# A change to a kernel

A Trainium2 kernel in Tile for eight cores. Each change is traced through the code before it is run; then its result is given, and at the end why.

## The inputs

From the reference program:

~~~python
kernel_name = 'mk_adaln_d2_jaxref_r4_b434e5'
~~~

The reference program's inputs, by name, type and shape, before any split over the cores:

~~~text
L0_attn_hidden_states: bfloat16 [4, 1024, 256]
L0_attn_Wq: bfloat16 [256, 256]
L0_attn_Wk_down: bfloat16 [64, 256]
L0_attn_Wv_down: bfloat16 [64, 256]
L0_attn_q_to_latent: bfloat16 [16, 16, 64]
L0_attn_v_up: bfloat16 [16, 64, 16]
L0_attn_Wout: bfloat16 [256, 256]
L0_ffn_Wr: bfloat16 [256, 16]
L0_ffn_br: bfloat16 [16]
L0_ffn_W1: bfloat16 [16, 256, 256]
L0_ffn_b1: bfloat16 [16, 256]
L0_ffn_g1: bfloat16 [16, 256]
L0_ffn_be1: bfloat16 [16, 256]
L0_ffn_W2: bfloat16 [16, 256, 256]
L0_ffn_b2: bfloat16 [16, 256]
L0_c: bfloat16 [4, 256]
L0_wmod: bfloat16 [256, 1536]
L1_attn_w_qkv: bfloat16 [768, 256]
L1_attn_w_proj: bfloat16 [256, 256]
L1_attn_b_proj: bfloat16 [256]
L1_attn_w_dwc: bfloat16 [256, 3]
L1_attn_b_dwc: bfloat16 [256]
L1_ffn_router_w: bfloat16 [256, 8]
L1_ffn_router_b: bfloat16 [8]
L1_ffn_expert_w: bfloat16 [8, 256, 256]
L1_ffn_expert_b: bfloat16 [8, 256]
L1_c: bfloat16 [4, 256]
L1_wmod: bfloat16 [256, 1536]
~~~

## The kernel

This version passes the check below. Parts that the changes do not touch are left out, as marked.

~~~python
import contextlib
import numpy as np
import ml_dtypes
import concourse.bass as bass
from concourse import mybir
from concourse.kernels.custom_comms.mesh import tile_mesh_allgather_device
BF = mybir.dt.bfloat16
F32 = mybir.dt.float32
I32 = mybir.dt.int32
ACTF = mybir.ActivationFunctionType
ALU = mybir.AluOpType
AX = mybir.AxisListType
# ... lines 13 to 37 left out
        for hq in range(4):
# ... lines 39 to 41 left out
def kernel(tc, ins, outs):
    nc = tc.nc
    out = outs[0]
    V, A, G, PE, SY = nc.vector, nc.scalar, nc.gpsimd, nc.tensor, nc.sync
# ... lines 46 to 52 left out
    with contextlib.ExitStack() as es:
        W = es.enter_context(tc.tile_pool(name="w", bufs=1))
        S = es.enter_context(tc.tile_pool(name="s", bufs=3))
        PS = es.enter_context(tc.tile_pool(name="ps", bufs=2, space=bass.MemoryType.PSUM))
        def pbig():
            return PS.tile([128, 2, 512], F32, name="pbig", tag="big", bufs=2)
        def pmid(name="pmid"):
            return PS.tile([128, 512], F32, name=name, tag="mid", bufs=2)
        def pacc(name="pacc"):
            return PS.tile([128, 512], F32, name=name, tag="acc", bufs=2)
        def bfv(ps):
            return ps.bitcast(BF)
# ... lines 65 to 74 left out
        A.dma_start(out=com[:, 0:456], in_=com_d[:, 0:456])
        load_wmod(A, 0, 0, 512)
        ident = com[:, 0:128]
        upper = com[:, 128:256]
        hmask = com[:, 256:264]
        iota1 = com[:, 264:328]
        ones = com[:, 328:456]
        denp = com[:, 456:584].rearrange("p (q x) -> p q x", q=4)
        bcsel = com[:, 584:1096].rearrange("p (q x) -> p q x", q=4)
        hid = ins["L0_attn_hidden_states"][0].rearrange("(j t c p) e -> c t p j e", t=2, c=2, p=64)
        xo = W.tile([128, 4, 256], BF, name="xo")
# ... lines 86 to 92 left out
        A.dma_start(out=wk_nat[0:64, :], in_=ins["L0_attn_Wk_down"][:, :])
        A.dma_start(out=wk_nat[64:128, :], in_=ins["L0_attn_Wk_down"][:, :])
        wq_nat = W.tile([128, 2, 256], BF, name="wq_nat")
        A.dma_start(out=wq_nat[:], in_=ins["L0_attn_Wq"][:, :].rearrange("(c p) e -> p c e", p=128))
        q2l = W.tile([128, 2, 64], BF, name="q2l")
        A.dma_start(out=q2l[:], in_=ins["L0_attn_q_to_latent"][:, :, :].rearrange("(c h) d l -> (h d) c l", c=2))
# ... lines 99 to 104 left out
        wout_nat = W.tile([128, 2, 256], BF, name="wout_nat")
        SY.dma_start(out=wout_nat[:], in_=ins["L0_attn_Wout"][:, :].rearrange("(c p) e -> p c e", p=128))
        wr = W.tile([128, 2, 16], BF, name="wr")
        SY.dma_start(out=wr[:], in_=ins["L0_ffn_Wr"][:, :].rearrange("(c p) e -> p c e", p=128))
        brow = W.tile([128, 16], BF, name="brow")
# ... lines 110 to 130 left out
        wp_nat = W.tile([128, 2, 256], BF, name="wp_nat")
        SY.dma_start(out=wp_nat[:], in_=ins["L1_attn_w_proj"][:, :].rearrange("(c p) e -> p c e", p=128))
        bprow = W.tile([1, 256], BF, name="bprow")
        SY.dma_start(out=bprow[:], in_=ins["L1_attn_b_proj"][:].unsqueeze(0))
# ... lines 135 to 141 left out
        SY.dma_start(out=rbrow[:], in_=ins["L1_ffn_router_b"][:].unsqueeze(0))
# ... lines 143 to 151 left out
        G.memset(mhalf[:], -0.5)
        sel16 = W.tile([128, 16, 64], BF, name="sel16")
        iotaE = W.tile([128, 64, 16], BF, name="iotaE")
        def layernorm(xs, n, tag):
            st = S.tile([128, n, 6], F32, name="st" + tag, tag="st%d" % n)
            mv = S.tile([128, n, 2], F32, name="mv" + tag, tag="mv%d" % n)
            rs = S.tile([128, n], F32, name="rs" + tag, tag="rs%d" % n)
            for i, x in enumerate(xs):
                V.bn_stats(out=st[:, i, :], in_=x)
                V.bn_aggr(out=mv[:, i, :], in_=st[:, i, :])
            V.tensor_scalar(out=rs[:], in0=mv[:, :, 1], scalar1=1e-5, scalar2=None, op0=ALU.add)
            G.tensor_tensor(out=rs[:], in0=rs[:], in1=mhalf[:, 0:n], op=ALU.pow)
            return mv, rs
        def norm_apply(dst, x, mv, rs, i):
            V.tensor_scalar(out=dst, in0=x, scalar1=mv[:, i, 0:1], scalar2=rs[:, i:i + 1], op0=ALU.subtract, op1=ALU.mult)
        mods = W.tile([128, 2, 6, 2], F32, name="mods")
        sc = W.tile([128, 2, 2], BF, name="sc")
        gmod = W.tile([128, 2, 2, 2], F32, name="gmod")
        gbc = W.tile([128, 2, 256], F32, name="gbc")
        def silu_c(ly):
            th = S.tile([128, 2], F32, name="th")
            A.activation(out=th[:], in_=cT[:, ly, :], func=ACTF.Tanh, scale=0.5)
            V.tensor_scalar(out=th[:], in0=th[:], scalar1=1.0, scalar2=0.5, op0=ALU.add, op1=ALU.mult)
            V.tensor_tensor(out=sc[:, ly, :], in0=th[:], in1=cT[:, ly, :], op=ALU.mult)
        def mod_cols(ly, ks):
            pm = pmid("modp")
            for k in ks:
                for cc in range(2):
                    col = 2 * k + cc
                    for kc in range(2):
                        PE.matmul(pm[:, col:col + 1], lhsT=wmod[:, ly, kc, col * 128:(col + 1) * 128],
                                  rhs=sc[:, ly, kc:kc + 1], start=(kc == 0), stop=(kc == 1))
            k0 = ks[0]
            V.tensor_copy(out=mods[:, ly, k0:k0 + len(ks), :].rearrange("p a b -> p (a b)"), in_=pm[:, 2 * k0:2 * (k0 + len(ks))])
# ... lines 186 to 192 stand in the diff
            V.tensor_scalar(out=sg[:], in0=src, scalar1=0.0, scalar2=2.0, op0=ALU.is_ge, op1=ALU.mult)
# ... lines 194 to 212 stand in the diff
        AT = AT_cm.__enter__()
        hT = AT.tile([128, 2, 8, 2, 64], BF, name="hT")
        def ln0(j):
            mv, rs = layernorm([xo[:, j, :], xt[:, j, :]], 2, "a")
            pt_ = pmid("tp")
            tv = bfv(pt_)[:, 0:512].rearrange("p (c o x) -> p c o x", c=2, o=2)
            for o, src in enumerate((xo, xt)):
                xn = S.tile([128, 256], BF, name="xn0", bufs=4)
                norm_apply(xn[:], src[:, j, :], mv, rs, o)
                for cc in range(2):
                    PE.transpose(tv[:, cc, o, :], xn[:, cc * 128:(cc + 1) * 128], ident)
            for cc in range(2):
                A.activation(out=hT[:, cc, 2 * j:2 * j + 2, :, :].rearrange("p a o x -> p o a x"),
                             in_=tv[:, cc].rearrange("p o (a x) -> p o a x", a=2),
                             func=ACTF.Identity, scale=mods[:, 0, 1, cc:cc + 1], bias=mods[:, 0, 0, cc:cc + 1])
        ln0(0)
        bd = AT.tile([128, 2, 8, 64], BF, name="bd", tag="bdwos")
        for hc in range(2):
            G.tensor_tensor(out=bd[:, hc], in0=q2l[:, hc:hc + 1, :].to_broadcast([128, 8, 64]),
                            in1=hmask.unsqueeze(2).to_broadcast([128, 8, 64]), op=ALU.mult)
        wkT = AT.tile([128, 2, 128], BF, name="wkT")
        pk = pmid("pk")
        for cc in range(2):
            PE.transpose(bfv(pk)[:, cc * 128:(cc + 1) * 128], wk_nat[:, cc * 128:(cc + 1) * 128], ident)
        V.tensor_scalar(out=wkT[:], in0=bfv(pk)[:, 0:256].rearrange("p (a b) -> p a b", a=2), scalar1=0.125,
                        scalar2=None, op0=ALU.mult)
        wql = AT.tile([128, 2, 1024], BF, name="wql", tag="wqlpw")
        for hc in range(2):
            pw = pbig()
            for cc in range(2):
                PE.matmul(pw[:, cc, :], lhsT=wq_nat[:, hc, cc * 128:(cc + 1) * 128], rhs=bd[:, hc].rearrange("p a b -> p (a b)"),
                          start=True, stop=True)
                if cc == 0:
                    A.copy(out=wql[:, cc, hc * 512:(hc + 1) * 512], in_=pw[:, cc, :])
                else:
                    V.tensor_copy(out=wql[:, cc, hc * 512:(hc + 1) * 512], in_=pw[:, cc, :])
        wv = AT.tile([128, 2, 256], BF, name="wv")
        pv = pmid("pv")
        for cc in range(2):
            PE.matmul(pv[:, cc * 256:(cc + 1) * 256], lhsT=wv_nat[:, cc * 128:(cc + 1) * 128],
                      rhs=vup[:].rearrange("p a b -> p (a b)"), start=True, stop=True)
        A.copy(out=wv[:].rearrange("p a b -> p (a b)"), in_=pv[:])
        for j in range(1, 4):
            ln0(j)
        kT = AT.tile([128, 8, 128], BF, name="kT")
        qT = AT.tile([128, 8, 512], BF, name="qT")
        vv = AT.tile([128, 8, 16, 32], BF, name="vv")
        G.memset(vv[:, :, :, 16:32], 0.0)
        def make_k(half):
            pk2 = pmid("pk2")
            for cc in range(2):
                PE.matmul(pk2[:], lhsT=wkT[:, cc, :], rhs=hT[:, cc, 4 * half:4 * half + 4].rearrange("p a b c -> p (a b c)"),
                          start=(cc == 0), stop=(cc == 1))
            V.tensor_copy(out=kT[:, 4 * half:4 * half + 4, :].rearrange("p a b -> p (a b)"), in_=pk2[:])
        def make_q(hp, eng):
            pq = pmid("pq")
            for cc in range(2):
                PE.matmul(pq[:].rearrange("p (a b) -> p a b", a=8), lhsT=wql[:, cc, hp * 128:(hp + 1) * 128],
                          rhs=hT[:, cc, :, 0, :], start=(cc == 0), stop=(cc == 1))
            if eng is A:
                A.copy(out=qT[:, hp, :], in_=pq[:])
            else:
                V.tensor_copy(out=qT[:, hp, :], in_=pq[:])
        def make_v(k, eng):
            pvv = pmid("pvv")
            for kk in range(2):
                for cc in range(2):
                    PE.matmul(pvv[:, kk * 256:(kk + 1) * 256], lhsT=hT[:, cc, k + kk].rearrange("p a b -> p (a b)"),
                              rhs=wv[:, cc, :], start=(cc == 0), stop=(cc == 1))
            o_ = vv[:, k:k + 2, :, 0:16]
            i_ = pvv[:].rearrange("p (k a b) -> p k a b", k=2, a=16)
            if eng is A:
# ... lines 285 to 343 stand in the diff
                    for k in blocks:
                        items.append((hp, k, 64 if k == nb - 1 else 128))
                chunks, cur, used = [], [], 0
                for it in items:
                    if used + it[2] > 512:
                        chunks.append(cur)
                        cur, used = [], 0
# ... lines 351 to 358 stand in the diff
                        for hh in range(2):
                            PE.matmul(st[:, hh, n:n + w_], lhsT=kT[64 * hh:64 * hh + 64, k, :],
                                      rhs=qT[64 * hh:64 * hh + 64, 2 * q + hp, 128 * j + 128 - w_:128 * j + 128],
                                      start=True, stop=True)
                        place[(hp, k)] = pos + n
                        n += w_
                    last_exp[0] = A.activation(out=pt_[:, :, pos:pos + n], in_=st[:, :, 0:n], func=ACTF.Exp)
                    for hp, k, w_ in ch:
                        if k == nb - 1:
                            o_ = place[(hp, nb - 2)]
                            wv_ = pt_[:, :, o_:o_ + 256].rearrange("p a (w x) -> p a w x", x=128)[:, :, :, 0:64]
# ... lines 370 to 431 stand in the diff
            PE.matmul(pcs[:, 16:32], lhsT=upper, rhs=sel[:, 1, :], start=False, stop=True)
            dd = S.tile([128, 2], F32, name="dd", bufs=2)
            V.tensor_tensor(out=dd[:], in0=m8[:, :, 0], in1=m8[:, :, 1], op=ALU.subtract)
            tau = S.tile([128, 2], F32, name="tau", bufs=2)
            A.activation(out=tau[:], in_=dd[:], func=ACTF.Tanh, scale=0.5)
            V.scalar_tensor_tensor(out=pmv[:, g], in0=pcs[:, 0:32].rearrange("p (t e) -> p t e", t=2), scalar=1.0, in1=sel[:],
                                   op0=ALU.add, op1=ALU.mult)
            Pm = F.tile([128, 2, 64, 16], BF, name="Pm", bufs=1)
# ... lines 440 to 445 stand in the diff
                    pg = pmid("pg")
                    for t in range(2):
                        PE.matmul(pg[:], lhsT=xn2[:, t, cc * 128:(cc + 1) * 128],
                                  rhs=Pm[:, t, :, 8 * half:8 * half + 8].rearrange("p s e -> p e s"), start=(t == 0), stop=(t == 1))
                    src = pg[:].rearrange("p (a b) -> p a b", a=8)
                    if g == 0 or cc == 0:
                        V.tensor_scalar(out=xg[:, cc, 8 * half:8 * half + 8, :], in0=src, scalar1=mods[:, 0, 4, cc:cc + 1],
                                        scalar2=mods[:, 0, 3, cc:cc + 1], op0=ALU.mult, op1=ALU.add)
# ... lines 454 to 459 stand in the diff
                ph = pmid("ph")
                for q in range(2):
                    for ei in range(2):
                        e = 4 * p2 + 2 * q + ei
                        o_ = ph[64 * ei:64 * ei + 64, q * 256:(q + 1) * 256]
                        PE.matmul(o_, lhsT=sel16[:, e, :], rhs=b12[:, 0, :], start=True, stop=False, tile_position=(0, 64 * ei))
                        for cc in range(2):
                            PE.matmul(o_, lhsT=xg[:, cc, e, :], rhs=w1[:, cc, e, :], start=False, stop=(cc == 1),
                                      tile_position=(0, 64 * ei))
                mv, rs = layernorm([ph[:, 0:256], ph[:, 256:512]], 2, "c")
                for q in range(2):
# ... lines 471 to 476 stand in the diff
                V.tensor_scalar(out=w2g[:], in0=tau[:], scalar1=-0.5, scalar2=0.5, op0=ALU.mult, op1=ALU.add)
                eq1 = S.tile([128, 2, 16], F32, name="eq1", bufs=2)
                V.tensor_tensor(out=eq1[:], in0=lg[:], in1=m8[:, :, 0:1].to_broadcast([128, 2, 16]), op=ALU.is_ge)
                V.tensor_tensor(out=eq1[:], in0=eq1[:], in1=tau[:].unsqueeze(2).to_broadcast([128, 2, 16]), op=ALU.mult)
                wgt = S.tile([128, 2, 16], BF, name="wgt", bufs=2)
                wgf = S.tile([128, 2, 16], F32, name="wgf", bufs=2)
                V.tensor_tensor(out=wgf[:], in0=sel[:], in1=w2g[:].unsqueeze(2).to_broadcast([128, 2, 16]), op=ALU.mult)
                V.tensor_tensor(out=wgt[:], in0=wgf[:], in1=eq1[:], op=ALU.add)
            for t in range(2):
                V.tensor_tensor(out=Pw[:, t], in0=Pm[:, t], in1=wgt[:, t:t + 1, :].to_broadcast([128, 64, 16]), op=ALU.mult)
            PT = F.tile([128, 8, 2, 128], BF, name="PT", bufs=2)
            for hf in range(2):
                ptp = pmid("ptp")
                for pr in range(4):
                    for t in range(2):
                        o_ = (pr * 2 + t) * 128
# ... lines 493 to 500 stand in the diff
                pzz = pbig()
                pz = pzz[:, 0, :]
                pzv = pz.rearrange("p (q c x) -> p q c x", q=2, c=2)
                for q in range(2):
                    p_ = 2 * p2 + q
                    for cc in range(2):
                        PE.matmul(pzv[:, q, cc, :], lhsT=b12[:, 2, cc * 128:(cc + 1) * 128],
                                  rhs=sel16[:, 2 * p_:2 * p_ + 2, :].rearrange("p a b -> p (a b)"), start=True, stop=False)
                        PE.matmul(pzv[:, q, cc, :], lhsT=z[:, p_, cc * 128:(cc + 1) * 128], rhs=dr[:, p_, :], start=False, stop=True)
                a = S.tile([128, 2, 2, 2, 64], BF, name="a")
                gl = A.activation(out=a[:].rearrange("p q c e x -> p (q c e x)"), in_=pz, func=ACTF.Gelu)
                after(gl, first_dep)
                for q in range(2):
                    for ei in range(2):
                        e = 4 * p2 + 2 * q + ei
                        o_ = pzz[64 * ei:64 * ei + 64, 1, q * 256:(q + 1) * 256]
                        PE.matmul(o_, lhsT=sel16[:, e, :], rhs=b12[:, 1, :], start=True, stop=False, tile_position=(0, 64 * ei))
                        for cc in range(2):
                            PE.matmul(o_, lhsT=a[:, q, cc, ei, :], rhs=w2[:, cc, e, :], start=False, stop=(cc == 1),
                                      tile_position=(0, 64 * ei))
                ye = S.tile([128, 2, 256], BF, name="ye")
                yef = ye[:].rearrange("p a b -> p (a b)")
                if p2 % 2 == 0 and g == 0:
                    V.tensor_copy(out=yef, in_=pzz[:, 1, :])
                else:
                    A.copy(out=yef, in_=pzz[:, 1, :])
                for q in range(2):
                    for t in range(2):
                        PE.matmul(ya[:, t * 256:(t + 1) * 256], lhsT=PT[:, 2 * p2 + q, t, :], rhs=ye[:, q, :],
                                  start=(p2 == 0 and q == 0 and t == 0), stop=(p2 == 3 and q == 1), skip_group_check=True)
            tmp = S.tile([128, 2, 256], F32, name="ytmp", bufs=2)
# ... lines 532 to 565 stand in the diff
            pbp = pmid("pbp")
            for oc in range(2):
                PE.matmul(pbp[:, oc:oc + 1], lhsT=bprow[:, oc * 128:(oc + 1) * 128], rhs=ones[0:1, 0:1], start=True, stop=True)
# ... lines 569 to 575 stand in the diff
                    PE.matmul(pbb[:, oc * 128:(oc + 1) * 128], lhsT=bdb[:, cc, :], rhs=wpT[:, cc, oc * 128:(oc + 1) * 128],
# ... lines 577 to 590 stand in the diff
        hh1 = F2.tile([128, 2, 512], BF, name="hh1")
        for g in range(2):
            mv, rs = layernorm([x2[:, 2 * g, :], x2[:, 2 * g + 1, :]], 2, "d")
            ptx = pmid("ptx")
            tv = bfv(ptx)[:, 0:512].rearrange("p (c x) -> p c x", c=2)
            for t in range(2):
                xn = S2.tile([128, 256], BF, name="xn3")
                norm_apply(xn[:], x2[:, 2 * g + t, :], mv, rs, t)
                for cc in range(2):
                    PE.transpose(tv[:, cc, 128 * t:128 * t + 128], xn[:, cc * 128:(cc + 1) * 128], ident)
            for cc in range(2):
                A.activation(out=hh1[:, cc, 256 * g:256 * g + 256], in_=tv[:, cc, :], func=ACTF.Identity,
                             scale=mods[:, 1, 1, cc:cc + 1], bias=mods[:, 1, 0, cc:cc + 1])
        halo = F2.tile([128, 2, 2, 8], BF, name="halo")
        V.tensor_copy(out=halo[:], in_=hh1[:].rearrange("p c (w x) -> p c x w", x=64)[:, :, 0:64:63, :])
        halos = F2.tile([128, 8, 32], BF, name="halos")
        tile_mesh_allgather_device(tc, halos[:], halo[:].rearrange("p a b c -> p (a b c)"), "R p f -> S p R f", replica_groups=GROUPS)
        kvp = pacc("kvp")
        for j in range(4):
            pkv = pmid("pkv")
# ... lines 611 to 613 left out
            V.tensor_scalar(out=r[:], in0=pkv[:, 0:256], scalar1=0.0, scalar2=1e-6, op0=ALU.max, op1=ALU.add)
            r2 = S2.tile([128, 256], F32, name="rk2", tag="f256b")
            A.activation(out=r2[:], in_=r[:], func=ACTF.Square)
            k3 = S2.tile([128, 256], F32, name="k3", tag="f256c")
            V.tensor_tensor(out=k3[:], in0=r[:], in1=r2[:], op=ALU.mult)
            ks = S.tile([128, 16], F32, name="ks")
            V.tensor_reduce(out=ks[:], in_=k3[:].rearrange("p (a b) -> p a b", a=16), axis=AX.X, op=ALU.add)
            kr = S.tile([128, 16], F32, name="kr")
            V.reciprocal(out=kr[:], in_=ks[:])
            kn = S2.tile([128, 16, 16], BF, name="kn")
            V.tensor_tensor(out=kn[:], in0=k3[:].rearrange("p (a b) -> p a b", a=16),
                            in1=kr[:].unsqueeze(2).to_broadcast([128, 16, 16]), op=ALU.mult)
            v1 = F2.tile([128, 16, 17], BF, name="v1", bufs=4)
            G.memset(v1[:, :, 16:17], 1.0)
            A.copy(out=v1[:, :, 0:16], in_=pkv[:, 256:512].rearrange("p (a b) -> p a b", a=16))
            for hc in range(2):
                PE.matmul(kvp[:, hc * 136:hc * 136 + 136], lhsT=kn[:, hc * 8:hc * 8 + 8, :].rearrange("p a b -> p (a b)"),
                          rhs=v1[:, hc * 8:hc * 8 + 8, :].rearrange("p a b -> p (a b)"),
                          start=(hc == 0 and j == 0), stop=(j == 3), skip_group_check=True)
        kvm = F2.tile([128, 2, 8, 17], F32, name="kvm")
        V.tensor_tensor(out=kvm[:], in0=kvp[:, 0:272].rearrange("p (h a b) -> p h a b", h=2, a=8),
                        in1=hmask.unsqueeze(1).unsqueeze(3).to_broadcast([128, 2, 8, 17]), op=ALU.mult)
        kvc = F2.tile([128, 2, 17], F32, name="kvc")
        V.tensor_reduce(out=kvc[:], in_=kvm[:].rearrange("p h a b -> p h b a"), axis=AX.X, op=ALU.add)
        kvs = F2.tile([128, 8, 34], F32, name="kvs")
        tile_mesh_allgather_device(tc, kvs[:], kvc[:].rearrange("p a b -> p (a b)"), "R p f -> S p R f", replica_groups=GROUPS)
        r3 = F2.tile([128, 2, 528], BF, name="r3")
        for oc in range(2):
            pq = pmid("pq1")
            for cc in range(2):
                PE.matmul(pq[:], lhsT=wqT[:, cc, oc * 128:(oc + 1) * 128], rhs=hh1[:, cc, :], start=(cc == 0), stop=(cc == 1))
            r = S2.tile([128, 512], F32, name="r", tag="f512a", bufs=2)
            V.tensor_scalar(out=r[:], in0=pq[:], scalar1=0.0, scalar2=1e-6, op0=ALU.max, op1=ALU.add)
            r2 = S2.tile([128, 512], F32, name="r2", tag="f512b", bufs=2)
            A.activation(out=r2[:], in_=r[:], func=ACTF.Square)
            V.tensor_tensor(out=r3[:, oc, 0:512], in0=r[:], in1=r2[:], op=ALU.mult)
        hx = F2.tile([128, 2, 16], BF, name="hx")
        V.tensor_copy(out=hx[:].rearrange("p a b -> p (a b)"), in_=halos[:, bass.ds(vpeer, 1), :].rearrange("p a b -> p (a b)"))
        pqx = pmid("pqx")
        for oc in range(2):
# ... lines 654 to 657 left out
        V.tensor_scalar(out=rx[:], in0=pqx[:, 0:32].rearrange("p (a b) -> p a b", a=2), scalar1=0.0, scalar2=1e-6,
                        op0=ALU.max, op1=ALU.add)
        rx2 = S.tile([128, 2, 16], F32, name="rx2")
        V.tensor_tensor(out=rx2[:], in0=rx[:], in1=rx[:], op=ALU.mult)
        V.tensor_tensor(out=r3[:, :, 512:528], in0=rx[:], in1=rx2[:], op=ALU.mult)
        kvt = F2.tile([128, 2, 17], F32, name="kvt")
        V.tensor_tensor(out=kvt[:].rearrange("p a b -> p (a b)"), in0=kvc[:].rearrange("p a b -> p (a b)"),
                        in1=kvs[:, bass.ds(vpeer, 1), :].rearrange("p a b -> p (a b)"), op=ALU.add)
        kvb = F2.tile([128, 2, 8, 17], BF, name="kvb")
        V.tensor_scalar(out=kvt[:, :, 16], in0=kvt[:, :, 16], scalar1=1e-6, scalar2=None, op0=ALU.add)
        V.tensor_tensor(out=kvb[:], in0=kvt[:].unsqueeze(2).to_broadcast([128, 2, 8, 17]),
                        in1=hmask.unsqueeze(1).unsqueeze(3).to_broadcast([128, 2, 8, 17]), op=ALU.mult)
# ... lines 670 to 688 left out
        V.tensor_copy(out=ox[:, :, 0, 0:8], in_=tx[:, :, 0:8])
        V.tensor_copy(out=ox[:, :, 1, 1:9], in_=tx[:, :, 8:16])
        V.tensor_copy(out=oo[:, :, :, 65], in_=ox[:, :, 0, bass.ds(vpar, 8)])
        V.tensor_copy(out=oo[:, :, :, 0], in_=ox[:, :, 1, bass.ds(vpar, 8)])
# ... lines 693 to 699 left out
        for j in range(4):
            py = pmid("py1")
            n_ = 0
# ... lines 703 to 714 left out
        for hf in range(2):
            mv, rs = layernorm([x3[:, 2 * hf, :], x3[:, 2 * hf + 1, :]], 2, "e")
            ptx = pmid("ptx")
# ... lines 718 to 727 left out
            plg = pmid("plg1")
# ... lines 729 to 752 left out
        V.tensor_copy(out=sel8[:], in_=ident[0:8, 0:8].unsqueeze(2).to_broadcast([8, 8, 128]))
        cc_ = es.enter_context(tc.collective(replica_groups=GROUPS, shared_outs=[e_[:] for e_ in every], sems=4))
        for hf in range(2):
# ... lines 756 to 760 left out
            for e2 in range(4):
# ... lines 762 to 770 left out
                for ei in range(2):
                    for t in range(2):
                        for cc in range(2):
                            PE.matmul(yb[:, t * 256:(t + 1) * 256], lhsT=hs[:, ei, cc, t * 128:(t + 1) * 128],
                                      rhs=we[:, cc, 2 * e2 + ei, :], start=False, stop=(e2 == 3 and ei == 1 and cc == 1),
                                      skip_group_check=True)
            tmp = S2.tile([128, 2, 256], F32, name="ytmp", bufs=2)
            for t in range(2):
# ... lines 779 to 781 left out
                inc = cc_.remote_dma_broadcast_einops(every[j][:], ob[:, j, :], remote_sem=cc_.sems[j], repeat="R p f -> S p R f")
# ... lines 783 to 786 left out
~~~

## The check

Each version is built for the chip and then run in the instruction-level simulator with its race detector on. The run must end, and the outputs must be finite and agree with the reference within bounds. A version can fail by a data race, a semaphore race, a deadlock, NaN or inf, wrong values, a read of memory that it has not written, or a refusal by the build. The simulator fills memory that was never written with NaN and refuses most reads of bytes that still belong to an earlier tile. Tile gives a tile its slot at its first write; tiles of one tag take their slots in the order in which the code first writes them, while other ready work may be reordered; a deadlock over slots is found when the kernel is built.

## Change 1, to the kernel above

~~~diff
--- before.py
+++ after.py
@@ -186,7 +186,7 @@
             for k in ks:
                 if k in (1, 4):
                     V.tensor_scalar(out=mods[:, ly, k, :], in0=mods[:, ly, k, :], scalar1=1.0, scalar2=None, op0=ALU.add)
-        def gates(ly):
+        def gate_vec(ly):
             src = mods[:, ly, 2:6:3, :]
             sg = S.tile([128, 2, 2], F32, name="sg")
             ab = S.tile([128, 2, 2], F32, name="ab")
@@ -194,19 +194,22 @@
             V.scalar_tensor_tensor(out=ab[:], in0=sg[:], scalar=-1.0, in1=src, op0=ALU.add, op1=ALU.mult)
             V.tensor_scalar(out=ab[:], in0=ab[:], scalar1=0.25, scalar2=None, op0=ALU.max)
             V.scalar_tensor_tensor(out=gmod[:, ly], in0=sg[:], scalar=-1.0, in1=ab[:], op0=ALU.add, op1=ALU.mult)
+        def gate_rows(ly):
             hi = S.tile([128, 2], BF, name="ghi")
             lo = S.tile([128, 2], F32, name="glo")
             V.tensor_copy(out=hi[:], in_=gmod[:, ly, 1, :])
             V.tensor_tensor(out=lo[:], in0=gmod[:, ly, 1, :], in1=hi[:], op=ALU.subtract)
             dg = S.tile([128, 2, 2, 128], BF, name="dg", bufs=1)
             for cc in range(2):
-                V.tensor_scalar(out=dg[:, 0, cc, :], in0=ident, scalar1=gmod[:, ly, 1, cc:cc + 1], scalar2=None, op0=ALU.mult)
-                V.tensor_scalar(out=dg[:, 1, cc, :], in0=ident, scalar1=lo[:, cc:cc + 1], scalar2=None, op0=ALU.mult)
+                G.tensor_scalar(out=dg[:, 0, cc, :], in0=ident, scalar1=gmod[:, ly, 1, cc:cc + 1], scalar2=None, op0=ALU.mult)
+                G.tensor_scalar(out=dg[:, 1, cc, :], in0=ident, scalar1=lo[:, cc:cc + 1], scalar2=None, op0=ALU.mult)
+            yield 4
             pg = pmid("pgate")
             for cc in range(2):
                 for q in range(2):
                     PE.matmul(pg[:, cc * 128:(cc + 1) * 128], lhsT=ones, rhs=dg[:, q, cc, :], start=(q == 0), stop=(q == 1))
             V.tensor_copy(out=gbc[:, ly, :], in_=pg[:, 0:256])
+            yield 1
         silu_c(0)
         mod_cols(0, (0, 1))
         AT_cm = tc.tile_pool(name="at", bufs=1)
@@ -285,59 +288,124 @@
                 A.copy(out=o_, in_=i_)
             else:
                 V.tensor_copy(out=o_, in_=i_)
-        make_k(0)
-        make_q(0, V)
-        make_q(1, A)
-        make_v(0, V)
-        make_q(2, V)
-        make_q(3, A)
-        make_q(4, V)
-        make_q(5, A)
-        make_q(6, V)
-        make_q(7, A)
-        make_v(2, V)
-        make_k(1)
-        make_v(4, V)
-        make_v(6, V)
-        V.tensor_copy(out=iotaE[:], in_=iota1.unsqueeze(2).to_broadcast([128, 64, 16]))
-        mod_cols(0, (2, 3, 4, 5))
-        gates(0)
         woT = AT.tile([128, 4, 256], BF, name="woT")
-        wos = AT.tile([128, 2, 512], BF, name="wos", tag="bdwos")
-        G.memset(wos[:], 0.0)
-        for ec in range(2):
-            V.tensor_scalar(out=wos[:, ec, :].rearrange("p (a b) -> p a b", b=32)[:, :, 0:16],
-                            in0=wout_nat[:, ec, :].rearrange("p (a b) -> p a b", b=16),
-                            scalar1=gmod[:, 0, 0, ec:ec + 1], scalar2=None, op0=ALU.mult)
-        po = pmid("po")
-        for q in range(4):
+        wrs = W.tile([128, 2, 16], BF, name="wrs")
+        rbias = W.tile([128, 16], F32, name="rbias")
+        def small_weights():
+            mod_cols(0, (2, 3, 4, 5))
+            gate_vec(0)
+            wos = AT.tile([128, 2, 512], BF, name="wos", tag="bdwos")
+            G.memset(wos[:], 0.0)
             for ec in range(2):
-                PE.transpose(bfv(po)[:, q * 256 + ec * 128:q * 256 + (ec + 1) * 128], wos[:, ec, q * 128:(q + 1) * 128], ident)
-        V.tensor_copy(out=woT[:].rearrange("p a b -> p (a b)"), in_=bfv(po)[:, 0:1024])
-        wrs = W.tile([128, 2, 16], BF, name="wrs")
-        for cc in range(2):
-            V.tensor_scalar(out=wrs[:, cc, :], in0=wr[:, cc, :], scalar1=mods[:, 0, 4, cc:cc + 1], scalar2=None, op0=ALU.mult)
-        sbb = W.tile([128, 2, 128], BF, name="sbb")
-        for cc in range(2):
-            V.tensor_scalar(out=sbb[:, cc, :], in0=ones, scalar1=mods[:, 0, 3, cc:cc + 1], scalar2=None, op0=ALU.mult)
-        pbr0 = pmid("pbr0")
-        for cc in range(2):
-            PE.matmul(pbr0[:, 0:16], lhsT=sbb[:, cc, :], rhs=wr[:, cc, :], start=(cc == 0), stop=False)
-        PE.matmul(pbr0[:, 0:16], lhsT=ones, rhs=brow[:], start=False, stop=True)
-        rbias = W.tile([128, 16], F32, name="rbias")
-        V.tensor_copy(out=rbias[:], in_=pbr0[:, 0:16])
-        G.memset(sel16[:], 0.0)
-        V.tensor_copy(out=sel16[0:16], in_=ident[0:16, 0:16].unsqueeze(2).to_broadcast([16, 16, 64]))
+                G.tensor_scalar(out=wos[:, ec, :].rearrange("p (a b) -> p a b", b=32)[:, :, 0:16],
+                                in0=wout_nat[:, ec, :].rearrange("p (a b) -> p a b", b=16),
+                                scalar1=gmod[:, 0, 0, ec:ec + 1], scalar2=None, op0=ALU.mult)
+            G.memset(sel16[:], 0.0)
+            V.tensor_copy(out=sel16[0:16], in_=ident[0:16, 0:16].unsqueeze(2).to_broadcast([16, 16, 64]))
+            for cc in range(2):
+                V.tensor_scalar(out=wrs[:, cc, :], in0=wr[:, cc, :], scalar1=mods[:, 0, 4, cc:cc + 1], scalar2=None, op0=ALU.mult)
+            sbb = W.tile([128, 2, 128], BF, name="sbb")
+            for cc in range(2):
+                G.tensor_scalar(out=sbb[:, cc, :], in0=ones, scalar1=mods[:, 0, 3, cc:cc + 1], scalar2=None, op0=ALU.mult)
+            yield 4
+            po = pmid("po")
+            for q in range(4):
+                for ec in range(2):
+                    PE.transpose(bfv(po)[:, q * 256 + ec * 128:q * 256 + (ec + 1) * 128], wos[:, ec, q * 128:(q + 1) * 128], ident)
+            V.tensor_copy(out=woT[:].rearrange("p a b -> p (a b)"), in_=bfv(po)[:, 0:1024])
+            yield 1
+            pbr0 = pmid("pbr0")
+            for cc in range(2):
+                PE.matmul(pbr0[:, 0:16], lhsT=sbb[:, cc, :], rhs=wr[:, cc, :], start=(cc == 0), stop=False)
+            PE.matmul(pbr0[:, 0:16], lhsT=ones, rhs=brow[:], start=False, stop=True)
+            V.tensor_copy(out=rbias[:], in_=pbr0[:, 0:16])
+            yield 2
+            yield from gate_rows(0)
         x1 = W.tile([128, 4, 256], F32, name="x1")
-        last_exp = [None]
-        def attention(j):
+        xn2s, lgs = {}, {}
+        tasks = []
+        clock = [0, 0]
+        def spawn(gen, delay=0, prio=1):
+            clock[1] += 1
+            tasks.append([clock[0] + delay, prio, clock[1], gen])
+        def run_due(budget):
+            n = 0
+            while True:
+                due = [t for t in tasks if t[0] <= clock[0]]
+                if not due:
+                    return
+                t = min(due, key=lambda t: (t[1], t[2]))
+                if t[1] > 0 and n >= budget:
+                    return
+                n += 1
+                try:
+                    t[0] = clock[0] + next(t[3])
+                except StopIteration:
+                    tasks.remove(t)
+        def unit_av(j, q, pt_, place, av, dn):
             nb = 2 * j + 2
-            ncol = nb * 128 - 64
+            order = [nb - 1] + list(range(nb - 1))
+            for n_, k in enumerate(order):
+                w_ = 64 if k == nb - 1 else 128
+                for part in range(2):
+                    for hp in range(2):
+                        for hh in range(2):
+                            hq = 2 * hp + hh
+                            o_ = place[(hp, k)]
+                            rows = slice(32 * hq, 32 * hq + 32)
+                            PE.matmul(av[rows, q, 128 - w_:128] if part == 0 else dn[rows, 128 - w_:128],
+                                      lhsT=vv[:, k, 4 * q + hq, :] if part == 0 else denp[:, q, :],
+                                      rhs=pt_[:, hh, o_:o_ + w_], start=(n_ == 0 and q == 0),
+                                      stop=(n_ == nb - 1 and (part == 0 or q == 3)),
+                                      skip_group_check=True, tile_position=(0, 32 * hq))
+            if q == 3:
+                spawn(tile_tail(j, av, dn), 2)
+            yield 1
+        def tile_tail(j, av, dn):
+            rec = S.tile([128, 128], BF, name="rec", bufs=2)
+            with nc.allow_low_precision("bf16 reciprocal feeds a bf16 product"):
+                V.reciprocal(out=rec[:], in_=dn[:, 0:128])
+            prb = pmid("prb").rearrange("p (q x) -> p q x", q=4)
+            for q in range(4):
+                PE.matmul(prb[:, q, :], lhsT=bcsel[:, q, :], rhs=rec[:], start=True, stop=True)
             hdT = S.tile([128, 4, 128], BF, name="hdT", bufs=2)
-            av = pacc("av").rearrange("p (q x) -> p q x", q=4)
-            dn = pacc("dnm")
+            osb = S.tile([128, 4, 128], F32, name="osb", bufs=1)
+            if j == 3:
+                A.copy(out=osb[:], in_=av)
+                V.tensor_tensor(out=hdT[:], in0=osb[:], in1=prb, op=ALU.mult)
+            else:
+                V.tensor_copy(out=osb[:], in_=prb)
+                V.tensor_tensor(out=hdT[:], in0=av, in1=osb[:], op=ALU.mult)
+            yield 2
+            py = pmid("py")
             for q in range(4):
-                pt_ = AT.tile([128, 2, 2 * 960 + 64], BF, name="pt", bufs=3)
+                PE.matmul(py[:, 0:256], lhsT=hdT[:, q, :], rhs=woT[:, q, :], start=(q == 0), stop=(q == 3))
+            V.tensor_tensor(out=x1[:, j, :], in0=py[:, 0:256], in1=xo[:, j, :], op=ALU.add)
+            g, t = j // 2, j % 2
+            if t == 0:
+                xn2s[g] = AT.tile([128, 2, 256], BF, name="xn2", bufs=2)
+                lgs[g] = S.tile([128, 2, 16], F32, name="lg", bufs=2)
+            xn2, lg = xn2s[g], lgs[g]
+            mv, rs = layernorm([x1[:, j, :]], 1, "b")
+            norm_apply(xn2[:, t, :], x1[:, j, :], mv, rs, 0)
+            yield 3
+            ptx = pmid("ptx")
+            for cc in range(2):
+                PE.transpose(bfv(ptx)[:, cc * 128:(cc + 1) * 128], xn2[:, t, cc * 128:(cc + 1) * 128], ident)
+            h2T = S.tile([128, 2, 128], BF, name="h2T")
+            V.tensor_copy(out=h2T[:].rearrange("p a b -> p (a b)"), in_=bfv(ptx)[:, 0:256])
+            yield 1
+            plg = pmid("plg")
+            for cc in range(2):
+                PE.matmul(plg[:, 0:16], lhsT=h2T[:, cc, :], rhs=wrs[:, cc, :], start=(cc == 0), stop=(cc == 1))
+            V.tensor_tensor(out=lg[:, t, :], in0=plg[:, 0:16], in1=rbias[:], op=ALU.add)
+            if j == 1:
+                spawn(ffn_a(0), 0)
+            yield 1
+        units = []
+        for j in range(4):
+            nb = 2 * j + 2
+            for q in range(4):
                 items = []
                 for hp in range(2):
                     blocks = list(range(nb)) if hp == 0 else [nb - 2, nb - 1] + list(range(nb - 2))
@@ -351,8 +419,18 @@
                     cur.append(it)
                     used += it[2]
                 chunks.append(cur)
+                units.append((j, q, chunks))
+        last_exp = [None]
+        def attention():
+            acc = {}
+            for j, q, chunks in units:
+                nb = 2 * j + 2
+                if q == 0:
+                    acc[j] = (pacc("av").rearrange("p (q x) -> p q x", q=4), pacc("dnm"))
+                pt_ = AT.tile([128, 2, 2 * 960 + 64], BF, name="pt", bufs=3)
                 pos, place = 0, {}
-                for ch in chunks:
+                for ci, ch in enumerate(chunks):
+                    yield (j, q, ci)
                     st = pbig()
                     n = 0
                     for hp, k, w_ in ch:
@@ -370,62 +448,19 @@
                             V.tensor_tensor(out=wv_, in0=wv_, in1=mask[:].unsqueeze(1).unsqueeze(1).to_broadcast([128, 2, 2, 64]),
                                             op=ALU.mult)
                     pos += n
-                order = [nb - 1] + list(range(nb - 1))
-                for n_, k in enumerate(order):
-                    w_ = 64 if k == nb - 1 else 128
-                    for part in range(2):
-                        for hp in range(2):
-                            for hh in range(2):
-                                hq = 2 * hp + hh
-                                o_ = place[(hp, k)]
-                                rows = slice(32 * hq, 32 * hq + 32)
-                                PE.matmul(av[rows, q, 128 - w_:128] if part == 0 else dn[rows, 128 - w_:128],
-                                          lhsT=vv[:, k, 4 * q + hq, :] if part == 0 else denp[:, q, :],
-                                          rhs=pt_[:, hh, o_:o_ + w_], start=(n_ == 0 and q == 0),
-                                          stop=(n_ == nb - 1 and (part == 0 or q == 3)),
-                                          skip_group_check=True, tile_position=(0, 32 * hq))
-            rec = S.tile([128, 128], BF, name="rec", bufs=2)
-            with nc.allow_low_precision("bf16 reciprocal feeds a bf16 product"):
-                V.reciprocal(out=rec[:], in_=dn[:, 0:128])
-            prb = pmid("prb").rearrange("p (q x) -> p q x", q=4)
-            for q in range(4):
-                PE.matmul(prb[:, q, :], lhsT=bcsel[:, q, :], rhs=rec[:], start=True, stop=True)
-            osb = S.tile([128, 4, 128], F32, name="osb", bufs=1)
-            if j == 3:
-                A.copy(out=osb[:], in_=av)
-                V.tensor_tensor(out=hdT[:], in0=osb[:], in1=prb, op=ALU.mult)
-            else:
-                V.tensor_copy(out=osb[:], in_=prb)
-                V.tensor_tensor(out=hdT[:], in0=av, in1=osb[:], op=ALU.mult)
-            py = pmid("py")
-            for q in range(4):
-                PE.matmul(py[:, 0:256], lhsT=hdT[:, q, :], rhs=woT[:, q, :], start=(q == 0), stop=(q == 3))
-            V.tensor_tensor(out=x1[:, j, :], in0=py[:, 0:256], in1=xo[:, j, :], op=ALU.add)
+                spawn(unit_av(j, q, pt_, place, *acc[j]), 2, 0)
         F = AT
         x2 = W.tile([128, 4, 256], F32, name="x2")
         pmv = W.tile([128, 2, 2, 16], BF, name="pmv")
+        fouts = {}
         def ffn_a(g):
-            xn2 = F.tile([128, 2, 256], BF, name="xn2", bufs=2)
-            plg = pmid("plg")
-            for t in range(2):
-                j = 2 * g + t
-                mv, rs = layernorm([x1[:, j, :]], 1, "b")
-                norm_apply(xn2[:, t, :], x1[:, j, :], mv, rs, 0)
-                ptx = pmid("ptx")
-                for cc in range(2):
-                    PE.transpose(bfv(ptx)[:, cc * 128:(cc + 1) * 128], xn2[:, t, cc * 128:(cc + 1) * 128], ident)
-                h2T = S.tile([128, 2, 128], BF, name="h2T")
-                V.tensor_copy(out=h2T[:].rearrange("p a b -> p (a b)"), in_=bfv(ptx)[:, 0:256])
-                for cc in range(2):
-                    PE.matmul(plg[:, 16 * t:16 * t + 16], lhsT=h2T[:, cc, :], rhs=wrs[:, cc, :], start=(cc == 0), stop=(cc == 1))
-            lg = S.tile([128, 2, 16], F32, name="lg", bufs=2)
-            V.tensor_tensor(out=lg[:], in0=plg[:, 0:32].rearrange("p (t e) -> p t e", t=2),
-                            in1=rbias[:].unsqueeze(1).to_broadcast([128, 2, 16]), op=ALU.add)
+            xn2, lg = xn2s[g], lgs[g]
             m8 = S.tile([128, 2, 8], F32, name="m8", bufs=2)
             for t in range(2):
                 V.max(out=m8[:, t, :], in_=lg[:, t, :])
             sel = S.tile([128, 2, 16], BF, name="sel", bufs=2)
             V.tensor_tensor(out=sel[:], in0=lg[:], in1=m8[:, :, 1:2].to_broadcast([128, 2, 16]), op=ALU.is_ge)
+            yield 2
             pcs = pmid("pcs")
             PE.matmul(pcs[:, 0:16], lhsT=upper, rhs=sel[:, 0, :], start=True, stop=True)
             PE.matmul(pcs[:, 16:32], lhsT=ones, rhs=sel[:, 0, :], start=True, stop=False)
@@ -440,6 +475,7 @@
             Pw = F.tile([128, 2, 64, 16], BF, name="Pw", tag="wqlpw", bufs=1)
             for t in range(2):
                 V.tensor_tensor(out=Pm[:, t], in0=iotaE[:], in1=pmv[:, g, t:t + 1, :].to_broadcast([128, 64, 16]), op=ALU.is_equal)
+            yield 3
             xg = F.tile([128, 2, 16, 64], BF, name="xg", bufs=1)
             for half in range(2):
                 for cc in range(2):
@@ -454,6 +490,7 @@
                     else:
                         A.activation(out=xg[:, cc, 8 * half:8 * half + 8, :], in_=src, func=ACTF.Identity,
                                      scale=mods[:, 0, 4, cc:cc + 1], bias=mods[:, 0, 3, cc:cc + 1])
+                    yield 1
             z = F.tile([128, 8, 256], BF, name="z", bufs=2)
             dr = F.tile([128, 8, 128], BF, name="dr", bufs=2)
             for p2 in range(4):
@@ -471,6 +508,7 @@
                     V.scalar_tensor_tensor(out=z[:, 2 * p2 + q, :], in0=ph[:, q * 256:(q + 1) * 256], scalar=mv[:, q, 0:1],
                                            in1=G1[:, 2 * p2 + q, :], op0=ALU.subtract, op1=ALU.mult)
                     G.tensor_tensor(out=dr[:, 2 * p2 + q, :], in0=ident, in1=rs[:, q:q + 1].to_broadcast([128, 128]), op=ALU.mult)
+                yield 2
             if True:
                 a_ = 0.5
                 w2g = S.tile([128, 2], F32, name="w2g", bufs=2)
@@ -493,8 +531,12 @@
                         for ei in range(2):
                             PE.transpose(bfv(ptp)[64 * ei:64 * ei + 64, o_:o_ + 128], Pw[:, t, :, 8 * hf + 2 * pr + ei], ident,
                                          tile_position=(0, 64 * ei))
-                V.tensor_copy(out=PT[:, 4 * hf:4 * hf + 4].rearrange("p a b c -> p (a b c)"), in_=bfv(ptp)[:, 0:1024])
-            return z, PT, dr
+                if g == 0 and hf == 0:
+                    A.copy(out=PT[:, 4 * hf:4 * hf + 4].rearrange("p a b c -> p (a b c)"), in_=bfv(ptp)[:, 0:1024])
+                else:
+                    V.tensor_copy(out=PT[:, 4 * hf:4 * hf + 4].rearrange("p a b c -> p (a b c)"), in_=bfv(ptp)[:, 0:1024])
+                yield 1
+            fouts[g] = (z, PT, dr)
         def ffn_b(g, z, PT, dr, first_dep):
             ya = pacc("ya")
             for p2 in range(4):
@@ -532,34 +574,40 @@
             V.tensor_tensor(out=tmp[:], in0=ya[:].rearrange("p (a b) -> p a b", a=2),
                             in1=gbc[:, 0:1, :].to_broadcast([128, 2, 256]), op=ALU.mult)
             V.tensor_tensor(out=x2[:, 2 * g:2 * g + 2, :], in0=tmp[:], in1=x1[:, 2 * g:2 * g + 2, :], op=ALU.add)
-        attention(0)
-        attention(1)
         wqT = W.tile([128, 2, 768], BF, name="wqT")
         wps = W.tile([128, 3, 2, 256], BF, name="wps")
         bias_bc = W.tile([128, 256], F32, name="bias_bc")
         def l1_weights():
             silu_c(1)
-            mod_cols(1, (0, 1, 2, 3, 4, 5))
-            gates(1)
+            yield 1
+            mod_cols(1, (0, 1, 2))
+            yield 1
+            mod_cols(1, (3, 4, 5))
+            gate_vec(1)
+            yield 2
+            yield from gate_rows(1)
             for cc in range(2):
                 pq_ = pmid("pwq")
                 for oc in range(6):
                     PE.transpose(bfv(pq_)[:, oc * 128:(oc + 1) * 128], wqkv_nat[:, oc, cc * 128:(cc + 1) * 128], ident)
                 V.tensor_copy(out=wqT[:, cc, :], in_=bfv(pq_)[:, 0:768])
+                yield 1
             wsc = W.tile([128, 2, 3], F32, name="wsc")
             V.tensor_copy(out=wsc[:], in_=wdw[:])
             V.tensor_scalar(out=wsc[:, :, 1], in0=wsc[:, :, 1], scalar1=1.0, scalar2=None, op0=ALU.add)
             wpg = W.tile([128, 2, 256], BF, name="wpg")
             for oc in range(2):
-                V.tensor_scalar(out=wpg[:, oc, :], in0=wp_nat[:, oc, :], scalar1=gmod[:, 1, 0, oc:oc + 1], scalar2=None, op0=ALU.mult)
+                G.tensor_scalar(out=wpg[:, oc, :], in0=wp_nat[:, oc, :], scalar1=gmod[:, 1, 0, oc:oc + 1], scalar2=None, op0=ALU.mult)
             wpT = W.tile([128, 2, 256], BF, name="wpT")
+            yield 3
             for cc in range(2):
                 pp_ = pmid("pwp")
                 for oc in range(2):
                     PE.transpose(bfv(pp_)[:, oc * 128:(oc + 1) * 128], wpg[:, oc, cc * 128:(cc + 1) * 128], ident)
                 V.tensor_copy(out=wpT[:, cc, :], in_=bfv(pp_)[:, 0:256])
                 for s in range(3):
-                    V.tensor_scalar(out=wps[:, s, cc, :], in0=wpT[:, cc, :], scalar1=wsc[:, cc, s:s + 1], scalar2=None, op0=ALU.mult)
+                    G.tensor_scalar(out=wps[:, s, cc, :], in0=wpT[:, cc, :], scalar1=wsc[:, cc, s:s + 1], scalar2=None, op0=ALU.mult)
+                yield 1
             bdb = W.tile([128, 2, 128], BF, name="bdb")
             V.tensor_copy(out=bdb[:], in_=bdw[:].unsqueeze(2).to_broadcast([128, 2, 128]))
             bpc = W.tile([128, 2], F32, name="bpc")
@@ -569,7 +617,8 @@
             V.tensor_tensor(out=bpc[:], in0=pbp[:, 0:2], in1=gmod[:, 1, 0, :], op=ALU.mult)
             dgb = W.tile([128, 2, 128], BF, name="dgb")
             for oc in range(2):
-                V.tensor_scalar(out=dgb[:, oc, :], in0=ident, scalar1=bpc[:, oc:oc + 1], scalar2=None, op0=ALU.mult)
+                G.tensor_scalar(out=dgb[:, oc, :], in0=ident, scalar1=bpc[:, oc:oc + 1], scalar2=None, op0=ALU.mult)
+            yield 3
             pbb = pmid("pbb")
             for oc in range(2):
                 for cc in range(2):
@@ -577,14 +626,36 @@
                               start=(cc == 0), stop=False)
                 PE.matmul(pbb[:, oc * 128:(oc + 1) * 128], lhsT=ones, rhs=dgb[:, oc, :], start=False, stop=True)
             V.tensor_copy(out=bias_bc[:], in_=pbb[:, 0:256])
-        l1_weights()
-        fA = ffn_a(0)
-        attention(2)
-        attention(3)
+            yield 1
+        with tc.manual_schedule(engines={mybir.EngineType.PE}):
+            make_k(0)
+            make_q(0, V)
+            make_q(1, A)
+            make_v(0, V)
+            pre = {(0, 1, 0): [lambda: make_q(2, V), lambda: make_q(3, A)],
+                   (0, 2, 0): [lambda: make_q(4, V), lambda: make_q(5, A)],
+                   (0, 3, 0): [lambda: make_q(6, V), lambda: make_q(7, A)],
+                   (1, 0, 0): [lambda: make_v(2, V)],
+                   (1, 2, 0): [lambda: make_k(1)],
+                   (1, 3, 0): [lambda: make_v(4, V)],
+                   (2, 3, 0): [lambda: make_v(6, V)]}
+            spawn(small_weights(), 2, 1)
+            for key in attention():
+                for f in pre.get(key, []):
+                    f()
+                if key == (1, 1, 0):
+                    V.tensor_copy(out=iotaE[:], in_=iota1.unsqueeze(2).to_broadcast([128, 64, 16]))
+                    spawn(l1_weights(), 0, 2)
+                run_due(2)
+                clock[0] += 1
+            while tasks:
+                run_due(4)
+                clock[0] += 1
         le = last_exp[0]
-        fB = ffn_a(1)
-        ffn_b(0, *fA, le)
-        ffn_b(1, *fB, le)
+        for _ in ffn_a(1):
+            pass
+        ffn_b(0, *fouts[0], le)
+        ffn_b(1, *fouts[1], le)
         AT_cm.__exit__(None, None, None)
         F2 = es.enter_context(tc.tile_pool(name="f", bufs=1, reuse_waits="tile"))
         S2 = es.enter_context(tc.tile_pool(name="s2", bufs=3, reuse_waits="tile"))
~~~

### Trace

1. Hunks, in order.
 - `gates` splits into `gate_vec` and the generator `gate_rows`. The `dg` products move from V to G, and `pgate` (tag "mid") follows a yield.
 - The straight run of `make_k/q/v` goes away. The weight setup becomes the generator `small_weights`, touching `wos` (tag "bdwos"), `sbb`, `po` and `pbr0`.
 - New scheduler: `tasks`, `clock`, `spawn`, `run_due`. New generators: `unit_av` (writes `av` and `dn`, tag "acc", bufs=2) and `tile_tail` (`rec`, `prb`, `osb`, `hdT`, `py`, `xn2`, `lg`).
 - `units` is precomputed. `attention()` becomes one generator over all j and spawns `unit_av`.
 - `ffn_a` and `l1_weights` become generators. One PT copy moves to A, and some weight products move to G.
 - The driver runs under `tc.manual_schedule(engines={mybir.EngineType.PE})` with a `pre` table.

2. Operands moved to G. `dg`, `wos`, `sbb`, `wpg`, `wps` and `dgb` are W, S or AT tiles. Their inputs `ident`, `ones`, `wout_nat`, `wp_nat`, `gmod`, `lo`, `mods`, `wpT`, `wsc` and `bpc` come from SBUF pools, with `bpc` formed by V out of `pbp`. The Trainium skill's PSUM page forbids GpSimd any PSUM operand; none is present here.

3. Are K, Q and V written before they are read? `make_q(2)` and `make_q(3)` come at key (0,1,0), before that chunk is emitted on resume, and it reads `qT[..., 2*q+hp, ...]` = 2, 3. `make_v(2)` is at (1,0,0), before any j=1 `unit_av` reads k=2, 3. `make_k(1)` is at (1,2,0), before j=2 needs k=4, 5. `make_v(4)` is at (1,3,0) and `make_v(6)` at (2,3,0), before the j=2 and j=3 units. Each read has an earlier writer.

4. Chunks per unit, from `if used + it[2] > 512`.
 - j=0: 128+64+128+64 = 384, one chunk.
 - j=1: hp 0 gives 448, and 448+128 = 576 splits, so two chunks.
 - j=2: 512, then 128+64+128+64+128 = 512, then 384, so three chunks.
 - j=3: 512, 448, 448, 512, so four chunks.

5. Clock of the keys, one per yield: (0,0..3,0) at clocks 0 to 3; (1,0,0) and (1,0,1) at 4 and 5; (1,1,0) at 6; (1,1,1) at 7; (1,2,0) at 8. The driver runs `run_due(2)`, then `clock[0] += 1`. Only then does the generator resume, emit the chunk and, after a unit's last chunk, call `spawn(unit_av(...), 2, 0)`.

6. Spawn times. `unit_av(0,0)` is spawned at clock 1 and due at 3; (0,1) is due at 4, (0,2) at 5, and (0,3), spawned at 4, at 6. `unit_av(1,0)` has its last chunk emitted at clock 6, so it is due at 8 with prio 0.

7. Slots of `pt` (bufs=3). The `pt` of (0,3) is first written at clock 4 and needs that of (0,0) released. `unit_av(0,0)` was emitted at clock 3, earlier on PE, so that reuse closes.

8. Slots of "acc" (bufs=2). `av(0)` and `dn(0)` are first written by `unit_av(0,0)` and fill both slots. `av(1)` and `dn(1)` are first written by `unit_av(1,0)`: part 0 at `n_ == 0` writes `av`, part 1 writes `dn`. Does the tail of j=0 come before that on PE? At clock 6, `unit_av(0,3)` runs (prio 0 ignores the budget) and reaches `if q == 3: spawn(tile_tail(j, av, dn), 2)`. The tail is therefore due at 8, with the default prio 1.

9. At clock 8 both are due. `min(due, key=lambda t: (t[1], t[2]))` compares prio first, so `unit_av(1,0)` with 0 is emitted whole before `tile_tail(0)` with 1. Every matmul of unit (1,0) thus precedes the four `prb` matmuls of `tile_tail(0)` in PE code order.

10. What releases the old slots? `dn(0)` has its last reader in `V.reciprocal(out=rec[:], in_=dn[:, 0:128])`, which needs only matmuls already issued. That slot can go to `av(1)`. `av(0)` is last read, for j=0, by the else branch: `V.tensor_copy(out=osb[:], in_=prb)` and then `V.tensor_tensor(out=hdT[:], in0=av, in1=osb[:], op=ALU.mult)`. This reader needs `prb`, written by PE.

11. So `dn(1)`'s first matmul waits for the `av(0)` release, that waits for `hdT`, that for `prb`, and the `prb` matmuls stand behind `dn(1)`'s matmul on PE. Could PE take `prb` earlier? The driver is inside `tc.manual_schedule` naming PE, whose evident sense is that PE keeps code order. The Trainium skill's TensorE page also says matmuls start and end in program order, with only weight loads pulled ahead. The cycle is PE to V to PE over a slot, and nothing printed breaks it. If slots rotate strictly instead, `av(1)` waits for `av(0)` and the cycle is the same.

12. Is the collision limited to j=0? `unit_av(1,3)`, spawned at 12, runs at 14, so `tile_tail(1)` is due at 16. `unit_av(2,0)`, spawned at 15, is due at 17. There the tail has a tick to spare unless its budget is spent. `unit_av(2,3)`, spawned at 24, runs at 26, making tail 2 due at 28; `unit_av(3,0)`, spawned at 28, is due at 30. Only the change from one-chunk units to two-chunk units loses the race, because four ticks separate the last j=0 key from the tail while j=1's first unit is ready just then.

13. Remaining places. "mid" tiles are written and drained within one segment between yields: `prb`, `py`, `ptx`, `plg`, `pcs`, each `pg`, `ph`, `ptp`. `Pw` shares "wqlpw" with `wql`, last read by `make_q(7)` at clock 3. `wos` follows `bd` in "bdwos", and `bd`'s readers were issued before the driver. `xn2s[1]` and `lgs[1]` are filled by the j=2 and j=3 tails before `ffn_a(1)`, since `while tasks` drains them. No second fault turns up.

14. Weighing. The slot cycle of steps 8 to 11 follows from fixed numbers in the code and does not depend on timing. It would be met while the build places PE's instructions, before any value is computed. The one reservation is the exact meaning of `manual_schedule`; if PE could still be reordered, `prb` could move ahead. The forecast is a deadlock over the "acc" slots.

Verdict before the run: it deadlocks (chance of passing: 8 in 100).

### Result

The version deadlocked.

~~~text
concourse.bass_interp.DeadlockException: Deadlock detected!
Tile dnm_483 (needed by I-604, InstMatmult from kernel.py::356) is waiting for a slot of tag 'acc' of pool 'ps' (bufs=2); all of that tag's slots are held by av_352, av_482.
If the tiles on a line above must be live at the same time, raise bufs= for their tag or give some of them another tag.
Core 0, ins I-605, InstMatmult from kernel.py::356 deadlocked waiting for instruction I-604, InstMatmult from kernel.py::356 to start in instruction I-605
Core 0, ins I-606, InstMatmult from kernel.py::356 deadlocked waiting for instruction I-605, InstMatmult from kernel.py::356 to start in instruction I-606
Core 0, ins I-610, InstMatmult from kernel.py::356 deadlocked waiting for instruction I-608, InstMatmult from kernels/tile_own_7
~~~

## Trying a fix

Steps 8 to 11 found it: `av_352` is tile 0's `av`, `av_482` tile 1's, and `dnm_483` the waiting `dn`. The first tail segment must precede `unit_av(1,0)`. Delay 1 alone fails: at clock 7 a finishing unit and `small_weights` spend the budget, so priority 0 is needed too.

~~~diff
--- before.py
+++ after.py
@@ -360,5 +360,5 @@
                                       skip_group_check=True, tile_position=(0, 32 * hq))
             if q == 3:
-                spawn(tile_tail(j, av, dn), 2)
+                spawn(tile_tail(j, av, dn), 1, 0)
             yield 1
         def tile_tail(j, av, dn):
~~~

First tail segments move to clocks 7, 15 and 27, before the next tiles' first units at 8, 17 and 30, so both "acc" slots drain. The new risk is delayed weight work: `woT` is emitted at 8, one tick before `py` at 9, and `rbias` at 10, before `plg` at 13. The first `pgate` falls at 22, before the second `dg` at 25. The space total is unchanged; a hidden fault in the operations moved to G remains possible. Chance of passing: 85 in 100.

The patched version passed the check.

The run confirms the cure for the check; the version was not run on a chip. Neither the delay of 1 nor the priority of 0 was run alone. The patch gives up one tick of delay before the first tail segment and the budget limit for every tail segment, though only the first needs to go ahead; weight work is pushed later. The order still rests on clock counts at `spawn`, not on a stated dependency, so a change to the chunks or `pre` needs a recount.

## Why change 1 failed

The deciding rule, that a slot frees only after its tile's last use, here a read, comes from the message together with the code's order: when the waiting engine's order is fixed and no other slot of the tag can come free, a reader that needs a later instruction of that engine can never free the slot. Before the change, the code wrote `attention(0)`'s `prb` matmuls and `hdT` ahead of every matmul of `attention(1)` into the accumulators, and no `manual_schedule` fixed PE's order, so no waiting claim on an "acc" slot stood ahead of `prb`.

On a chip. The build stops while the instructions are being ordered, so no program exists and nothing reaches a chip.

The trace in hindsight. The forecast was right. Steps 8 to 11 decided it: the tie at clock 8, prio 0 first, then `prb` behind the matmul that needs the old `av` slot. One count is false. Step 12 says "four ticks separate the last j=0 key from the tail"; that key, (0,3,0), is at clock 3 and the tail is due at 8, which is five. Four is the distance from the spawn of `unit_av(0,3)` at 4. The tie is unaffected. Step 11 rested on the "evident sense" of `manual_schedule`, whose definition is not printed; the message's chain of I-605 waiting for I-604 agrees with it, and the patched version, which changes only when the tail is due and its priority, passed. Step 11's alternative of strict rotation is settled too: the new `av` got a slot, and the new `dn` is the waiter.

To carry over. When a change fixes one engine's order by a hand-written scheduler, work out the clock, the priority and the budget left for every task that releases a pool slot against the task that next claims it. If the claim waits on that engine and the only releaser needs an instruction that stands behind the claim in its fixed order, the build deadlocks.
